# A change to a kernel

A Trainium2 kernel in Tile for eight cores. Each change is traced through the code before it is run; then its result is given, and at the end why.

## The inputs

From the reference program:

~~~python
kernel_name = 'mk_conv_preact_d2_conv_nchw192_r2_4ca40f'
~~~

The reference program's inputs, by name, type and shape, before any split over the cores:

~~~text
x: bfloat16 [4, 96, 128, 128]
L0_conv_ln_w: bfloat16 [96]
L0_conv_ln_b: bfloat16 [96]
L0_conv_q_w: bfloat16 [96, 96]
L0_conv_q_dw: bfloat16 [96, 1, 3, 3]
L0_conv_kv_w: bfloat16 [48, 96]
L0_conv_kv_dw: bfloat16 [48, 1, 3, 3]
L0_conv_proj_w: bfloat16 [96, 96]
L0_conv_temperature: bfloat16 [8, 1, 1]
L1_conv_w1: bfloat16 [96, 96, 1, 1]
L1_conv_w3: bfloat16 [96, 96, 3, 3]
L1_conv_w5: bfloat16 [96, 96, 5, 5]
L1_conv_wd: bfloat16 [96, 96, 3, 3]
L1_conv_wf: bfloat16 [96, 384, 1, 1]
~~~

## The kernel

This version passes the check below.

~~~python
import numpy as np
import concourse.bass as bass
import concourse.tile as tile
from concourse import mybir
from concourse.libnrt import (
    PhysicalAddress,
    get_dma_mask_from_physical,
    logical_to_physical_core_id,
)
from contextlib import ExitStack
BF = mybir.dt.bfloat16
F32 = mybir.dt.float32
ALU = mybir.AluOpType
AF = mybir.ActivationFunctionType
AX = mybir.AxisListType
ENG = mybir.EngineType
PSUM = bass.MemoryType.PSUM
C = 96
W = 128
HR = 64
GROUPS = [list(range(8))]
PROD = ((2, ((10, 5),)), (3, ((2, 6), (6, 7))), (0, ((0, 0), (11, 3))), (1, ((4, 2), (8, 4))))
NW = 8
UNITS = [(r, 8) for r in range(0, 56, 8)] + [(56, 4), (60, 4)]
ZW = 250
def input_shard_spec():
    return {"x": (("core_a", "core_b"), None, None, None)}
def _consts():
    import ml_dtypes
    bf = ml_dtypes.bfloat16
    gm = np.zeros((128, 2, 128), np.float32)
    for j in range(2):
        for p in range(128):
            c = (p if p < 96 else p - 32) if j == 0 else p % 64
            gm[c // 3 * 3 : c // 3 * 3 + 3, j, p] = 1.0 / (3 * 16384)
    gm = gm.reshape(128, 256)
    cen = np.zeros((128, 96), np.float32)
    cen[:96] = np.eye(96) - 1.0 / 96
    kid = np.zeros((128, 24), np.float32)
    kid[96:120] = np.eye(24)
    neg = np.zeros((128, 24), np.float32)
    neg[:48, 12:] = -1e30
    neg[48:96, :12] = -1e30
    rowm = np.zeros((128, 4), np.float32)
    for p in range(128):
        rowm[p, p // 32] = 1.0
    f32c = np.concatenate([gm, cen, kid, neg, rowm], axis=1)
    ident = np.eye(128, dtype=np.float32).astype(bf)
    selb = np.zeros((8, 1024 + 96), np.float32)
    for r in range(8):
        selb[r, r * 128 : r * 128 + 96] = 1.0
        selb[r, 1024 + r * 12 : 1024 + r * 12 + 12] = 1.0
    mask = np.zeros((8, 128, 2), np.float32)
    ones = np.zeros((8, 70, 130), np.float32)
    for r in range(8):
        mask[r, :, 0] = r % 2
        mask[r, :, 1] = 1 - r % 2
        ones[r, :, 1:129] = 1.0
        if r % 2 == 0:
            ones[r, :3] = 0.0
        else:
            ones[r, 67:] = 0.0
    return f32c, ident, selb.astype(bf), mask, ones.astype(bf)
def kernel(tc, ins, outs):
    nc = tc.nc
    V, S, T, P = nc.vector, nc.scalar, nc.tensor, nc.gpsimd
    x, out = ins["x"], outs[0]
    f32c_np, ident_np, selb_np, mask_np, ones_np = _consts()
    f32c_d = nc.inline_tensor(f32c_np, name="f32c")
    ident_d = nc.inline_tensor(ident_np, name="identc")
    selb_d = nc.inline_tensor(selb_np, name="selbc")
    mask_d = nc.inline_tensor(mask_np, name="maskc")
    ones_d = nc.inline_tensor(ones_np, name="onesc")
    pid = nc.sync.partition_id()
    half = pid % 2
    with ExitStack() as es:
        per = es.enter_context(tc.sbuf_pool(name="per", bufs=1))
        f32c = per.tile([128, 404], F32, name="f32c_t")
        ident = per.tile([128, 128], BF, name="ident")
        maskt = per.tile([128, 2], F32, name="mask_t")
        XA = per.tile([C, 68, 132], BF, name="XA")
        Wc = per.tile([128, 4, NW, C], BF, name="Wc")
        g2 = per.tile([128, 2, 2], F32, name="g2")
        nm2 = per.tile([C, 1], F32, name="nm2")
        eps5 = per.tile([128, 1], F32, name="eps5")
        Wp = per.tile([C, 2, NW, C], BF, name="Wp")
        MT = per.tile([128, 4, 128], BF, name="MT")
        VC = per.tile([128, 17, W], BF, name="VC")
        X = per.tile([C, 70, W], BF, name="X")
        gm = f32c[0:96, 0:256]
        cen = f32c[0:96, 256:352]
        kid = f32c[:, 352:376]
        negm = f32c[0:96, 376:400]
        rowm = f32c[:, 400:404]
        ps = es.enter_context(tc.tile_pool(name="ps", bufs=1, space=PSUM))
        def pa(name):
            return ps.tile([128, 2, 512], F32, name=name, tag="pa", bufs=2)
        def pb(name):
            return ps.tile([128, 512], F32, name=name, tag="pb", bufs=2)
        def pc(name):
            return ps.tile([128, 512], F32, name=name, tag="pc", bufs=1)
        acc = ps.tile([128, 512], F32, name="acc", tag="acc", bufs=1)
        ee = ExitStack()
        bufs = {}
        ea = ee.enter_context(tc.sbuf_pool(name="early", bufs=1))
        XR = ea.tile([128, 35, 2, 130], BF, name="XR")
        for tag, shape, n in (("TT", [128, 4, 4, 130], 3), ("g", [C, 8, W], 2), ("sq", [C, 8, W], 2)):
            for i in range(n):
                bufs[tag, i] = ea.tile(shape, BF, name=f"{tag}b{i}")
        VP = ea.tile([128, 68, 32], BF, name="VP")
        Z = ea.tile([128, HR, ZW], BF, name="Z")
        selb = ea.tile([8, 1120], BF, name="selb")
        sel = selb[:, 0:1024].rearrange("r (y c) -> r y c", y=8)
        sel8 = selb[:, 1024:1120]
        onesb = ea.tile([128, 1], BF, name="onesb")
        onesf = ea.tile([128, 96], F32, name="onesf")
        qw = ea.tile([C, C], BF, name="qw")
        kw = ea.tile([24, C], BF, name="kw")
        vw = ea.tile([24, C], BF, name="vw")
        dwb = ea.tile([97, 144, 9], BF, name="dwb")
        lnc = ea.tile([C, 2], BF, name="lnc")
        pw = ea.tile([C, C], BF, name="pw")
        tmp8 = ea.tile([8, 1], BF, name="tmp8")
        w1 = ea.tile([C, C], BF, name="w1")
        w3 = ea.tile([C, C, 9], BF, name="w3")
        w5 = ea.tile([C, C, 25], BF, name="w5")
        wd = ea.tile([C, C, 9], BF, name="wd")
        wf = ea.tile([C, 4 * C], BF, name="wf")
        dj = ea.tile([128, 4], F32, name="dj")
        V.memset(eps5[:], 1e-5)
        S.activation(dj[:, 0:1], eps5[:], AF.Sqrt)
        V.memset(onesb[:], 1.0)
        V.memset(XR[96:128], 0.0)
        V.memset(XR[0:96, :, :, 0:1], 0.0)
        V.memset(XR[0:96, :, :, 129:130], 0.0)
        xi = x[0]
        sp, aq = nc.sync, nc.scalar
        def flat2(ap):
            return ap.rearrange("c o a b -> (c o a b)")
        for k in range(4):
            sp.dma_start(out=X[:, 3 + 16 * k : 19 + 16 * k, :], in_=xi[:, bass.ds(half * 64 + 16 * k, 16), :])
        aq.dma_start(out=ident[:], in_=ident_d[:, :])
        aq.dma_start(out=qw[:], in_=ins["L0_conv_q_w"][:, :])
        aq.dma_start(out=kw[:], in_=ins["L0_conv_kv_w"][0:24, :])
        aq.dma_start(out=vw[:], in_=ins["L0_conv_kv_w"][24:48, :])
        aq.dma_start(out=lnc[:, 0:1], in_=ins["L0_conv_ln_w"][:].unsqueeze(1))
        aq.dma_start(out=lnc[:, 1:2], in_=ins["L0_conv_ln_b"][:].unsqueeze(1))
        aq.dma_start(out=f32c[:], in_=f32c_d[:, :])
        kvd = ins["L0_conv_kv_dw"]
        P.dma_start(out=dwb[:, 24:120, :].rearrange("p o t -> p (o t)"), in_=flat2(ins["L0_conv_q_dw"][:, :, :, :]).partition_broadcast(97))
        P.dma_start(out=dwb[:, 0:24, :].rearrange("p o t -> p (o t)"), in_=flat2(kvd[24:48, :, :, :]).partition_broadcast(97))
        P.dma_start(out=dwb[:, 120:144, :].rearrange("p o t -> p (o t)"), in_=flat2(kvd[0:24, :, :, :]).partition_broadcast(97))
        P.dma_start(out=selb[:], in_=selb_d[:, :])
        sp.dma_start(out=X[:, 0:3, :], in_=xi[:, bass.ds(half * 61, 3), :])
        sp.dma_start(out=X[:, 67:70, :], in_=xi[:, bass.ds(half * 61 + 64, 3), :])
        sp.dma_start(out=maskt[:], in_=mask_d[bass.ds(pid, 1), :, :].rearrange("o p m -> (o p) m"))
        sp.dma_start(
            out=XR[96:97].rearrange("p s t w -> p (s t w)"),
            in_=ones_d[bass.ds(pid, 1), :, :].rearrange("o h w -> o (h w)"),
        )
        sp.dma_start(out=wf[:], in_=ins["L1_conv_wf"][:, :, :, :].rearrange("o m a b -> o (m a b)"))
        sp.dma_start(out=w5[:], in_=ins["L1_conv_w5"][:, :, :, :].rearrange("o m a b -> o m (a b)"))
        sp.dma_start(out=w3[:], in_=ins["L1_conv_w3"][:, :, :, :].rearrange("o m a b -> o m (a b)"))
        sp.dma_start(out=wd[:], in_=ins["L1_conv_wd"][:, :, :, :].rearrange("o m a b -> o m (a b)"))
        sp.dma_start(out=w1[:], in_=ins["L1_conv_w1"][:, :, :, :].rearrange("o m a b -> o (m a b)"))
        sp.dma_start(out=pw[:], in_=ins["L0_conv_proj_w"][:, :])
        sp.dma_start(out=tmp8[:], in_=ins["L0_conv_temperature"][:, :, :].rearrange("h a b -> h (a b)"))
        def x_pixels(g):
            t = pa(f"xt{g}")
            for r in range(8):
                T.matmul(t[:, r // 4, (r % 4) * C : (r % 4 + 1) * C], lhsT=X[:, 3 + 8 * g + r, :], rhs=ident[0:C, 0:C], start=True, stop=True)
            S.copy(
                Z[:, 8 * g : 8 * g + 8, 0:C].rearrange("p (b r) c -> p b r c", b=2),
                t[:, :, 0 : 4 * C].rearrange("p b (r c) -> p b r c", r=4),
            )
        V.memset(Z[:, :, 96:97], 1.0)
        bst = ea.tile([C, 8, 6], F32, name="bst")
        for g in range(8):
            if g % 2 == 0:
                x_pixels(g)
                for r in range(8 * g, 8 * g + 8):
                    T.matmul(acc[0:96, 256:353], lhsT=Z[:, r, 0:C], rhs=Z[:, r, 0:97], start=(r == 0), stop=(r == 55))
            else:
                for q in range(2):
                    V.bn_stats(bst[:, g - 1 + q, :], X[:, 3 + 8 * g + 4 * q : 7 + 8 * g + 4 * q, :].rearrange("c h w -> c (h w)"))
        mv = ea.tile([C, 2], F32, name="mv")
        V.bn_aggr(mv[:], bst[:].rearrange("c k s -> c (k s)"))
        E1 = ea.tile([C, 2], F32, name="E1")
        R1 = ea.tile([C, 2], F32, name="R1")
        sx = ea.tile([C, 2], F32, name="sx")
        junk = ea.tile([128, 128], F32, name="junk")
        ex2 = ea.tile([C, 1], F32, name="ex2")
        own2 = ea.tile([C, 1], F32, name="own2")
        V.scalar_tensor_tensor(ex2[:], mv[:, 0:1], mv[:, 0:1], mv[:, 1:2], ALU.mult, ALU.add)
        V.scalar_tensor_tensor(junk[0:96, 0:96], acc[0:96, 256:352], 1.0, ident[0:96, 0:96], ALU.mult, ALU.mult, accum_out=own2[:])
        V.scalar_tensor_tensor(E1[:, 0:1], mv[:, 0:1], 4096.0, acc[0:96, 352:353], ALU.mult, ALU.add)
        V.scalar_tensor_tensor(E1[:, 1:2], ex2[:], 4096.0, own2[:], ALU.mult, ALU.add)
        def swap(dst, src, stream):
            with tc.collective(replica_groups=GROUPS, stream=stream, shared_outs=[dst], sems=1) as cc:
                for arm in tc.SwitchCoreId([ENG.Pool], n=128):
                    peer = logical_to_physical_core_id(arm.logical ^ 1)
                    pa_ = PhysicalAddress.from_phys(peer)
                    mask = get_dma_mask_from_physical(arm.pa.phys, peer)
                    cc.remote_dma(dst, src, remote_sem=cc.sems[0], pid=pa_.pnc, routing_id=pa_.rid, dma_engine_mask=mask)
                cc.wait_inc(cc.sems[0], 16, acquire=[dst])
        swap(R1[:], E1[:], "stats")
        V.tensor_tensor(sx[:], E1[:], R1[:], ALU.add)
        def group_norm(dst, sums, n, name):
            t = pb(name)
            for j in range(n):
                T.matmul(t[:, 2 * j : 2 * j + 2], lhsT=gm[:, j * 128 : (j + 1) * 128], rhs=sums, start=True, stop=True)
            tv = t[:, 0 : 2 * n].rearrange("p (j s) -> p j s", s=2)
            V.tensor_copy(dst[:, :, 0:1], tv[:, :, 0:1])
            nv = ea.tile([128, n, 1], F32, name=name + "v")
            nw = ea.tile([128, n, 1], F32, name=name + "w")
            V.tensor_tensor(nw[:], dst[:, :, 0:1], dst[:, :, 0:1], ALU.mult)
            V.tensor_tensor(nv[:], tv[:, :, 1:2], nw[:], ALU.subtract)
            V.tensor_scalar(nv[:], nv[:], 0.0, None, ALU.max)
            S.activation(nv[:], nv[:], AF.Sqrt, bias=eps5[:])
            V.reciprocal(dst[:, :, 1:2], nv[:])
        g1 = ea.tile([128, 1, 2], F32, name="g1")
        group_norm(g1, sx[:], 1, "gn1")
        b1 = ea.tile([C, 1], F32, name="b1")
        V.scalar_tensor_tensor(b1[:], g1[0:96, 0, 0:1], -1.0, g1[0:96, 0, 1:2], ALU.mult, ALU.mult)
        lnf = ea.tile([C, 2], F32, name="lnf")
        P.tensor_copy(lnf[:], lnc[:])
        L = ea.tile([C, 97], F32, name="L")
        P.tensor_scalar(L[:, 0:96], cen, lnf[:, 0:1], None, ALU.mult)
        P.tensor_copy(L[:, 96:97], lnf[:, 1:2])
        t = pb("wtp")
        T.matmul(t[0:96, 0:24], lhsT=vw[:], rhs=ident[0:24, 0:24], start=True, stop=True)
        T.matmul(t[0:96, 24:120], lhsT=qw[:], rhs=ident[0:96, 0:96], start=True, stop=True)
        T.matmul(t[0:96, 120:144], lhsT=kw[:], rhs=ident[0:24, 0:24], start=True, stop=True)
        WTf = ea.tile([C, 144], F32, name="WTf")
        S.copy(WTf[:], t[0:96, 0:144])
        t = pb("wat")
        T.matmul(t[0:97, 0:144], lhsT=L[:], rhs=WTf[:], start=True, stop=True)
        waT = ea.tile([97, 2, 144], F32, name="waT")
        for n, sc in enumerate((1.0, 0.5)):
            S.activation(waT[:, n, :], t[0:97, 0:144], AF.Copy, scale=sc)
        W12 = ea.tile([128, 4, 3, 144], BF, name="W12")
        P.memset(W12[96:128], 0.0)
        dwv = dwb[:].rearrange("p o (y x) -> p y x o", y=3)
        dws = ea.tile([97, 3, 3, 144], F32, name="dws")
        def wab(n):
            return waT[:, n : n + 1, :].to_broadcast([97, 3, 144])
        P.tensor_tensor(dws[:, 0], dwv[:, 0], dwv[:, 2], ALU.add)
        P.tensor_tensor(dws[:, 1], dws[:, 0], dwv[:, 1], ALU.add)
        P.tensor_tensor(dws[:, 2], dws[:, 0], dwv[:, 1], ALU.subtract)
        P.tensor_tensor(W12[0:97, 0], dwv[:, 0], wab(0), ALU.mult)
        P.tensor_tensor(W12[0:97, 1], dws[:, 1], wab(1), ALU.mult)
        P.tensor_tensor(W12[0:97, 2], dws[:, 2], wab(1), ALU.mult)
        P.tensor_tensor(W12[0:97, 3], dwv[:, 2], wab(0), ALU.mult)
        P.memset(Z[:, :, 241:250], 0.0)
        P.memset(VP[:, :, 24:32], 0.0)
        P.memset(MT[:, :, 96:128], 0.0)
        P.memset(XA[:, :, 0:2], 0.0)
        P.memset(XA[:, :, 130:132], 0.0)
        def ln_chunk(k):
            i0, n = (8 * k - 2, 8) if k else (0, 6)
            g = bufs["g", k % 2]
            sq = bufs["sq", k % 2]
            V.tensor_scalar(g[:, 0:n, :], X[:, i0 : i0 + n, :], g1[0:96, 0, 1:2], b1[:], ALU.mult, ALU.add)
            S.activation(sq[:, 0:n, :], g[:, 0:n, :], AF.Square)
            yield
            st = misc[:, 16 * (k % 2) : 16 + 16 * (k % 2)]
            for r in range(n):
                T.matmul(st[:, r : r + 1], lhsT=g[:, r, :], rhs=onesb[0:96, :], start=True, stop=True)
                T.matmul(st[:, n + r : n + r + 1], lhsT=sq[:, r, :], rhs=onesb[0:96, :], start=True, stop=True)
            s2 = ea.tile([128, 16], F32, name=f"s2{k}", tag="s2", bufs=2)
            va = ea.tile([128, 8], F32, name=f"va{k}", tag="va", bufs=2)
            mm = ea.tile([128, 8], F32, name=f"mm{k}", tag="mm", bufs=2)
            rr = ea.tile([128, 8], BF, name=f"rr{k}", tag="rr", bufs=2)
            V.tensor_scalar(s2[:, 0 : 2 * n], st[:, 0 : 2 * n], 1.0 / 96, None, ALU.mult)
            V.tensor_tensor(mm[:, 0:n], s2[:, 0:n], s2[:, 0:n], ALU.mult)
            V.tensor_tensor(va[:, 0:n], s2[:, n : 2 * n], mm[:, 0:n], ALU.subtract)
            V.tensor_scalar(va[:, 0:n], va[:, 0:n], 0.0, None, ALU.max)
            S.activation(va[:, 0:n], va[:, 0:n], AF.Sqrt, bias=eps5[:])
            with nc.allow_low_precision("scale of bf16 data"):
                V.reciprocal(rr[:, 0:n], va[:, 0:n])
            if k == 0:
                V.tensor_scalar(rr[:, 0:3], rr[:, 0:3], maskt[:, 0:1], None, ALU.mult)
            if k == 8:
                V.tensor_scalar(rr[:, 5:8], rr[:, 5:8], maskt[:, 1:2], None, ALU.mult)
            yield
            rt = misc[0:8, 128:256]
            T.matmul(rt[0:n], lhsT=rr[:, 0:n], rhs=ident[:], start=True, stop=True)
            rts = ea.tile([8, 128], BF, name=f"rts{k}", tag="rts", bufs=2)
            S.copy(rts[0:n, :], rt[0:n])
            yield
            for q in range(0, n, 4):
                m = min(4, n - q)
                bc = pb(f"bc{k}_{q}")
                for r in range(m):
                    T.matmul(bc[:, r * W : (r + 1) * W], lhsT=sel[0:n, q + r, :], rhs=rts[0:n, :], start=True, stop=True)
                V.tensor_tensor(
                    XR[0:96, (i0 + q) // 2 : (i0 + q + m) // 2, :, 1:129],
                    bc[0:96, 0 : m * W].rearrange("p (s t w) -> p s t w", t=2, w=W),
                    g[:, q : q + m, :].rearrange("p (s t) w -> p s t w", t=2),
                    ALU.mult,
                )
            r0, r1 = (4 * k - 2, 4 * k + 2) if k else (0, 2)
            n = r1 - r0
            TT = bufs["TT", k % 3]
            E0, E1 = XR[:, r0:r1, 0, :], XR[:, r0 + 1 : r1 + 1, 0, :]
            O0, O1 = XR[:, r0:r1, 1, :], XR[:, r0 + 1 : r1 + 1, 1, :]
            (V if k == 0 else P).tensor_tensor(TT[:, 0, 0:n, :], E0, E1, ALU.subtract)
            V.tensor_tensor(TT[:, 1, 0:n, :], O0, E1, ALU.add)
            V.tensor_tensor(TT[:, 2, 0:n, :], E1, O0, ALU.subtract)
            (V if k == 0 else P).tensor_tensor(TT[:, 3, 0:n, :], O1, O0, ALU.subtract)
            for r in range(r0, r1):
                pairs[r] = (TT, r - r0)
            yield
        pairs = {}
        def grams(r):
            if r in (0, 33):
                return
            for i in (2 * r - 2, 2 * r - 1):
                T.matmul(acc[:, 0:120], lhsT=Z[:, i, 121:249], rhs=Z[:, i, 121:241], start=(i == 0), stop=(i == 63), skip_group_check=True)
                T.matmul(acc[:, 128:153], lhsT=Z[:, i, 0:128], rhs=Z[:, i, 96:121], start=False, stop=(i == 63), skip_group_check=True)
        def qkv_pair(r):
            TT, i = pairs.pop(r)
            halo = r == 0 or r == 33
            n = 24 if halo else 144
            A = pa(f"A{r}")
            for comp, b, o in ((1, 1, 0), (2, 1, n), (0, 0, 0), (3, 0, n)):
                for dx in range(3):
                    T.matmul(A[:, b, o : o + n], lhsT=TT[:, comp, i, dx : dx + W], rhs=W12[:, comp, dx, 0:n], start=(dx == 0), stop=(dx == 2))
            ev = ea.tile([128, 4, 144], BF, name=f"ev{r}", tag="ev", bufs=3)
            uw = ea.tile([128, 2, 144], BF, name=f"uw{r}", tag="uw", bufs=3)
            S.copy(
                ev[:, :, 0:n].rearrange("p (b t) c -> p b t c", b=2),
                A[:, :, 0 : 2 * n].rearrange("p b (t c) -> p b t c", t=2),
            )
            V.tensor_tensor(uw[:, 0, 0:n], ev[:, 2, 0:n], ev[:, 3, 0:n], ALU.add)
            V.tensor_tensor(uw[:, 1, 0:n], ev[:, 2, 0:n], ev[:, 3, 0:n], ALU.subtract)
            h = 2 * r - 2
            dst = VP[:, 2 * r : 2 * r + 2, 0:24] if halo else Z[:, h : h + 2, 97:241]
            V.tensor_tensor(dst, ev[:, 0:2, 0:n], uw[:, :, 0:n], ALU.add)
            if not halo:
                P.tensor_copy(VP[:, 2 * r : 2 * r + 2, 0:24], Z[:, h : h + 2, 97:121])
        vdone = [0]
        def vt(upto):
            while 2 * vdone[0] + 2 <= upto:
                g0 = vdone[0]
                m = 2 if 2 * g0 + 4 <= upto else 1
                t = misc[:, 256:512]
                for i in range(m):
                    T.matmul(t[:, i * W : (i + 1) * W], lhsT=VP[:, 4 * (g0 + i) : 4 * (g0 + i) + 4, :].rearrange("p r c -> p (r c)"), rhs=ident[:], start=True, stop=True)
                S.copy(VC[:, g0 : g0 + m, :].rearrange("p g w -> p (g w)"), t[:, 0 : m * W])
                vdone[0] += m
        wfT = ea.tile([C, 4, C], BF, name="wfT")
        Wc0 = ea.tile([128, 4, NW, C], F32, name="Wc0")
        Wx = ea.tile([C, 2, NW, C], F32, name="Wx")
        def l1_weights(dx):
            if dx == 0:
                t = pb("wft")
                for b in range(4):
                    T.matmul(t[0:96, b * C : (b + 1) * C], lhsT=wf[:, b * C : (b + 1) * C], rhs=ident[0:C, 0:C], start=True, stop=True)
                S.copy(wfT[:], t[0:96, 0:384].rearrange("p (b c) -> p b c", b=4))
            t = pb(f"weff{dx}")
            for dy in range(5):
                terms = [(w5[:, :, dy * 5 + dx], 2)]
                if 1 <= dy <= 3 and 1 <= dx <= 3:
                    terms.append((w3[:, :, (dy - 1) * 3 + dx - 1], 1))
                if dy % 2 == 0 and dx % 2 == 0:
                    terms.append((wd[:, :, (dy // 2) * 3 + dx // 2], 3))
                if dy == 2 and dx == 2:
                    terms.append((w1[:], 0))
                for n, (wt, b) in enumerate(terms):
                    T.matmul(t[0:96, dy * C : (dy + 1) * C], lhsT=wt, rhs=wfT[:, b, :], start=(n == 0), stop=(n == len(terms) - 1))
            dst = Wx[:, dx - 3] if dx >= 3 else Wc0[0:96, dx]
            S.copy(dst[:, 0:5, :], t[0:96, 0 : 5 * C].rearrange("p (y c) -> p y c", y=5))
            hv = ea.tile([C, 3, C], F32, name=f"hv{dx}", tag="hv", bufs=2)
            P.tensor_tensor(hv[:, 2, :], dst[:, 0, :], dst[:, 2, :], ALU.add)
            P.tensor_tensor(hv[:, 0, :], hv[:, 2, :], dst[:, 1, :], ALU.add)
            P.tensor_tensor(hv[:, 1, :], hv[:, 2, :], dst[:, 1, :], ALU.subtract)
            P.tensor_scalar(dst[:, 5:7, :], hv[:, 0:2, :], 0.5, None, ALU.mult)
            P.tensor_tensor(dst[:, 7, :], dst[:, 4, :], dst[:, 3, :], ALU.subtract)
            if dx >= 3:
                nc.sync.dma_start(out=Wc0[96:128, dx - 3], in_=Wx[64:96, dx - 3])
                nc.sync.dma_start(out=Wc0[64 * (dx - 3) : 64 * (dx - 2), 3], in_=Wx[0:64, dx - 3])
        projT = ea.tile([C, C], BF, name="projT")
        temp = ea.tile([C, 1], F32, name="temp")
        def prep_misc():
            t = pb("prt")
            T.matmul(t[0:96, 0:96], lhsT=pw[:], rhs=ident[0:C, 0:C], start=True, stop=True)
            T.matmul(t[0:96, 96:97], lhsT=sel8, rhs=tmp8[:], start=True, stop=True)
            S.copy(projT[:], t[0:96, 0:96])
            S.copy(temp[:], t[0:96, 96:97])
            P.memset(onesf[:], 1.0)
        misc = pc("misc")
        lns = [ln_chunk(k) for k in range(9)]
        for _ in range(4):
            next(lns[0])
        next(lns[1])
        next(lns[1])
        for k in range(9):
            rs = range(4 * k - 2, 4 * k + 2) if k else range(0, 2)
            for n, r in enumerate(rs):
                qkv_pair(r)
                if k == 0:
                    next(lns[1])
                    if n == 1:
                        next(lns[2])
                elif k < 8:
                    if n == 0:
                        next(lns[k + 1])
                    elif n == 1:
                        next(lns[k + 1])
                    elif n == 2:
                        next(lns[k + 1])
                    elif k < 7:
                        next(lns[k + 2])
                if r >= 2:
                    grams(r - 2)
            if k >= 1:
                vt(rs[0])
            if k % 2 == 0 and k < 8:
                x_pixels(k + 1)
            if 1 <= k <= 5:
                l1_weights(k - 1)
            if k == 6:
                prep_misc()
        grams(32)
        grams(33)
        vt(34)
        EX = ea.tile([128, 50], F32, name="EX")
        RX = ea.tile([128, 50], F32, name="RX")
        V.memset(EX[:], 0.0)
        V.tensor_copy(EX[:, 0:24], acc[:, 96:120])
        V.scalar_tensor_tensor(junk[0:120, 0:120], acc[0:120, 0:120], 1.0, ident[0:120, 0:120], ALU.mult, ALU.mult, accum_out=EX[0:120, 24:25])
        V.tensor_copy(EX[:, 25:50], acc[:, 128:153])
        swap(RX[:], EX[:], "pair")
        SS = ea.tile([128, 50], F32, name="SS")
        V.tensor_tensor(SS[:], EX[:], RX[:], ALU.add)
        kd = ea.tile([128, 24], F32, name="kd")
        V.tensor_scalar(kd[96:120, :], kid[96:120, :], SS[96:120, 24:25], None, ALU.mult)
        t = pc("skk")
        T.matmul(t[0:96, 0:24], lhsT=onesf[96:120, 0:96], rhs=kd[96:120, :], start=True, stop=True)
        nrm = ea.tile([C, 25], F32, name="nrm")
        V.tensor_scalar(nrm[:, 24:25], SS[0:96, 24:25], 1e-24, None, ALU.max)
        V.tensor_scalar(nrm[:, 0:24], t[0:96, 0:24], 1e-24, None, ALU.max)
        S.activation(nrm[:], nrm[:], AF.Sqrt)
        S.activation(dj[0:96, 1:2], nrm[:, 24:25], AF.Exp, scale=0.0)
        inv = ea.tile([C, 25], F32, name="inv")
        V.reciprocal(inv[:], nrm[:])
        V.tensor_tensor(inv[:, 24:25], inv[:, 24:25], temp[:], ALU.mult)
        z = ea.tile([C, 24], F32, name="z")
        V.scalar_tensor_tensor(z[:], SS[0:96, 0:24], inv[:, 24:25], inv[:, 0:24], ALU.mult, ALU.mult)
        V.tensor_tensor(z[:], z[:], negm, ALU.add)
        mx = ea.tile([C, 1], F32, name="mx")
        V.tensor_reduce(mx[:], z[:], AX.X, ALU.max, negate=True)
        pe = ea.tile([C, 24], F32, name="pe")
        sm = ea.tile([C, 1], F32, name="sm")
        S.activation(pe[:], z[:], AF.Exp, bias=mx[:], accum_out=sm[:])
        ism = ea.tile([C, 1], F32, name="ism")
        V.reciprocal(ism[:], sm[:])
        AB = ea.tile([C, 4, 32], BF, name="AB")
        AS = ea.tile([C, 128], BF, name="AS")
        P.memset(AB[:], 0.0)
        P.memset(AS[:], 0.0)
        V.tensor_scalar(AB[:, :, 0:24], pe[:].unsqueeze(1).to_broadcast([C, 4, 24]), ism[:], None, ALU.mult)
        V.tensor_scalar(AS[:, 97:121], pe[:], ism[:], None, ALU.mult)
        t = pc("mt")
        T.matmul(t[:, 0:96], lhsT=AB[:].rearrange("c r j -> c (r j)"), rhs=projT[:], start=True, stop=True)
        T.matmul(t[:, 128:224], lhsT=AS[:], rhs=projT[:], start=True, stop=True)
        T.matmul(t[0:96, 256:280], lhsT=projT[:], rhs=AB[:, 0, 0:24], start=True, stop=True)
        MTs = ea.tile([128, C], F32, name="MTs")
        S.copy(MTs[96:128, :], t[96:128, 128:224])
        Mo = ea.tile([C, 24], F32, name="Mo")
        S.copy(Mo[:], t[0:96, 256:280])
        S.activation(dj[0:96, 2:3], Mo[:, 0:1], AF.Sqrt, scale=0.0)
        for r in range(4):
            V.tensor_scalar(MT[:, r, 0:96], t[:, 0:96], rowm[:, r : r + 1], None, ALU.mult)
        t = pb("ms")
        T.matmul(t[0:96, 0:25], lhsT=MTs[96:121, :], rhs=SS[96:121, 25:50], start=True, stop=True)
        sums = ea.tile([C, 2], F32, name="sums")
        u = ea.tile([C, 24], F32, name="u")
        du = ea.tile([C, 1], F32, name="du")
        V.scalar_tensor_tensor(u[:], SS[0:96, 26:50], 2.0, t[0:96, 1:25], ALU.mult, ALU.add)
        V.tensor_tensor(sums[:, 0:1], sx[:, 0:1], t[0:96, 0:1], ALU.add)
        V.scalar_tensor_tensor(junk[0:96, 0:24], u[:], 1.0, Mo[:], ALU.mult, ALU.mult, accum_out=du[:])
        V.tensor_tensor(sums[:, 1:2], sx[:, 1:2], du[:], ALU.add)
        group_norm(g2, sums[:], 2, "gn2")
        m2 = g2[0:96, 0, 0:1]
        V.tensor_scalar(nm2[:], m2, -1.0, None, ALU.mult)
        a0, a1 = g2[:, 0, 1:2], g2[:, 1, 1:2]
        S.activation(Wc[:, 0], Wc0[:, 0], AF.Copy, scale=a0)
        V.tensor_scalar(Wp[:, 0], Wx[:, 0], a0[0:96], None, ALU.mult)
        P.tensor_scalar(Wc[0:96, 2], Wc0[0:96, 2], a0[0:96], None, ALU.mult)
        S.activation(Wc[:, 1], Wc0[:, 1], AF.Copy, scale=a0)
        V.tensor_scalar(Wp[:, 1], Wx[:, 1], a0[0:96], None, ALU.mult)
        S.activation(Wc[:, 3], Wc0[:, 3], AF.Copy, scale=a1)
        ee.close()
        la = es.enter_context(tc.sbuf_pool(name="late", bufs=1))
        XP = XA[:].rearrange("p (s t) w -> p s t w", t=2)
        TAs = {}
        def x1_rows(gq):
            t = ps.tile([128, 512], F32, name=f"x1{gq}", tag="pc" if gq % 2 else "acc", bufs=1)
            for r in range(4):
                T.matmul(t[:, r * W : (r + 1) * W], lhsT=MT[:, r, :], rhs=VC[:, gq, :], start=True, stop=True)
            r0 = 4 * gq
            V.scalar_tensor_tensor(
                XA[:, r0 : r0 + 4, 2:130],
                t[0:96, 0:512].rearrange("p (r w) -> p r w", r=4),
                nm2[:],
                X[:, r0 + 1 : r0 + 5, :],
                ALU.add,
                ALU.add,
            )
            if gq == 0:
                V.tensor_scalar(XA[:, 0:2, 2:130], XA[:, 0:2, 2:130], maskt[0:96, 0:1], None, ALU.mult)
            if gq == 16:
                V.tensor_scalar(XA[:, 66:68, 2:130], XA[:, 66:68, 2:130], maskt[0:96, 1:2], None, ALU.mult)
        def combine(i):
            TA = la.tile([128, 2, 13, 132], BF, name=f"TA{i}", tag="TA", bufs=5)
            TAs[i] = TA
            s = 2 * i
            def E(o, n=2):
                return XP[:, s + o : s + o + n, 0, :]
            def O(o, n=2):
                return XP[:, s + o : s + o + n, 1, :]
            def D(j, n=2):
                return TA[0:96, 0, j : j + n, :]
            G = V if i < 1 else P
            G.tensor_tensor(D(10, 3), O(0, 3), E(1, 3), ALU.add)
            V.tensor_tensor(D(2), E(1), O(0), ALU.subtract)
            V.tensor_copy(D(6), E(2))
            V.tensor_tensor(D(0), E(0), E(1), ALU.subtract)
            P.tensor_tensor(D(4), O(1), O(0), ALU.subtract)
            G.tensor_tensor(D(8), E(2), O(2), ALU.add)
        def widen(i):
            TA = TAs[i]
            f0, f1 = (TA[:, j].rearrange("p i w -> p (i w)") for j in range(2))
            for r0, r1 in ((0, 4), (4, 8), (8, 13)):
                S.copy(f1[0:64, r0 * 132 : r1 * 132], f0[0:64, r0 * 132 : r1 * 132])
            for r0, r1 in ((0, 8), (8, 13)):
                V.tensor_copy(f1[64:128, r0 * 132 : r1 * 132 - 1], f0[0:64, r0 * 132 + 1 : r1 * 132])
            P.dma_start(out=f0[96:128, 0:1713], in_=f0[64:96, 3:1716])
        ys = [la.tile([128, 4 * C + 32], BF, name=f"y{i}") for i in range(3)]
        for y in ys:
            P.memset(y[:, 4 * C :], 0.0)
        gath = [
            nc.dram_tensor(f"gath{u}", [C, 7, n * W], BF)[:, :, :] if u < 2 else la.tile([C, 7, n * W], BF, name=f"gath{u}")[:]
            for u, (_, n) in enumerate(UNITS)
        ]
        def conv(i):
            TA = TAs.pop(i)
            ev = la.tile([128, 4, 2, C], BF, name=f"cev{i}", tag="cev", bufs=2)
            uw = la.tile([128, 2, 2, C], BF, name=f"cuw{i}", tag="cuw", bufs=2)
            t = pa(f"cv{i}")
            for pr in range(2):
                r = pr
                for blk, prods in PROD:
                    n, last = 0, (5 if i == 0 else 4) * len(prods) - 1
                    for i0, w in prods:
                        for j in range(5 if i == 0 else 4):
                            if j < 3:
                                kk = 96 if i == 0 or j == 2 else 128
                                lhsT, rhs = TA[0:kk, 0, i0 + r, j : j + W], Wc[0:kk, j, w, :]
                            elif i == 0:
                                lhsT, rhs = TA[0:96, 0, i0 + r, j : j + W], Wp[:, j - 3, w, :]
                            else:
                                lhsT, rhs = TA[:, 1, i0 + r, 3 : 3 + W], Wc[:, 3, w, :]
                            T.matmul(
                                t[:, pr, blk * C : (blk + 1) * C],
                                lhsT=lhsT,
                                rhs=rhs,
                                start=(n == 0),
                                stop=(n == last),
                            )
                            n += 1
                S.copy(ev[:, :, pr, :], t[:, pr, 0 : 4 * C].rearrange("p (b c) -> p b c", b=4))
            V.tensor_tensor(uw[:, 0], ev[:, 2], ev[:, 3], ALU.add)
            V.tensor_tensor(uw[:, 1], ev[:, 2], ev[:, 3], ALU.subtract)
            V.tensor_tensor(
                ys[i % 3][:, 0 : 4 * C],
                ev[:, 0:2].rearrange("p t r c -> p (t r c)"),
                uw[:].rearrange("p t r c -> p (t r c)"),
                ALU.add,
            )
        def finish(i):
            tt = pb(f"yt{i}")
            for r in range(4):
                b = (r % 2) * 2 + r // 2
                T.matmul(tt[:, r * W : (r + 1) * W], lhsT=ys[i % 3][:, b * C : b * C + 128], rhs=ident[:], start=True, stop=True)
            u = max(n for n, (r0, _) in enumerate(UNITS) if r0 <= 4 * i)
            o = 4 * i - UNITS[u][0]
            V.scalar_tensor_tensor(
                X[:, 4 * i : 4 * i + 4, :],
                tt[0:96, 0:512].rearrange("p (r w) -> p r w", r=4),
                m2,
                XA[:, 4 * i + 2 : 4 * i + 6, 2:130],
                ALU.add,
                ALU.add,
            )
            if o + 4 == UNITS[u][1]:
                ship(u)
        with tc.collective(replica_groups=GROUPS, shared_outs=gath, sems=len(UNITS)) as cc:
            def ship(u):
                for arm in tc.SwitchCoreId([ENG.Pool, ENG.SP], n=128):
                    rank = arm.logical % 8
                    base = arm.logical - rank
                    dst = logical_to_physical_core_id(base)
                    pa_ = PhysicalAddress.from_phys(dst)
                    flat = X[:, UNITS[u][0] : sum(UNITS[u]), :].rearrange("c h w -> c (h w)")
                    if rank != 0:
                        mask = get_dma_mask_from_physical(arm.pa.phys, dst)
                        cc.remote_dma(gath[u][:, rank - 1], flat, remote_sem=cc.sems[u], pid=pa_.pnc, routing_id=pa_.rid, dma_engine_mask=mask)
                    else:
                        if u == 0:
                            cc.wait_entry_barrier(synchronizes=[gath[0]])
                        tot = sum(
                            get_dma_mask_from_physical(logical_to_physical_core_id(base + s), dst).bit_count()
                            for s in range(1, 8)
                        )
                        p0, p1 = UNITS[u][0] * W, sum(UNITS[u]) * W
                        def dst_of(b):
                            return out[b].rearrange("c (f h) w -> c f (h w)", f=2)[:, :, p0:p1]
                        nc.sync.dma_start(out=dst_of(0)[:, 0], in_=flat)
                        cc.wait_inc(cc.sems[u], tot, acquire=[gath[u]])
                        nc.sync.dma_start(out=dst_of(0)[:, 1], in_=gath[u][:, 0])
                        for b in range(1, 4):
                            nc.sync.dma_start(out=dst_of(b), in_=gath[u][:, 2 * b - 1 : 2 * b + 1])
            x1_rows(0)
            for i in range(4):
                x1_rows(i + 1)
                combine(i)
                if i >= 2:
                    widen(i - 1)
            for i in range(16):
                conv(i)
                if i >= 1:
                    finish(i - 1)
                if i + 3 < 16:
                    widen(i + 3)
                if i + 5 < 17:
                    x1_rows(i + 5)
                if i + 4 < 16:
                    combine(i + 4)
            finish(15)
~~~

## The check

Each version is built for the chip and then run in the instruction-level simulator with its race detector on. The run must end, and the outputs must be finite and agree with the reference within bounds. A version can fail by a data race, a semaphore race, a deadlock, NaN or inf, wrong values, a read of memory that it has not written, or a refusal by the build. The simulator fills memory that was never written with NaN and refuses most reads of bytes that still belong to an earlier tile. Tile gives a tile its slot at its first write; tiles of one tag take their slots in the order in which the code first writes them, while other ready work may be reordered; a deadlock over slots is found when the kernel is built. The race detector takes semaphore waits and drains, with what follows from them, as order. Queue order serves between TensorE's matmuls and transposes, except in the row-tile case below; on another engine it does not order a compute instruction's write after an earlier compute instruction's read, whatever the distance. It also counts as data races, when nothing orders them, two engines on one PSUM bank and 32-partition quadrant, reads included; two matmuls from different row tiles of one tiling mode into one bank and quadrant; and two Pool instructions in which different Q7 cores both read or both write the same 16 partitions, the cores being counted from each operand's start partition. A wait on an engine's compute instruction covers its earlier compute instructions. Most reads of SBUF or PSUM bytes last written under another tensor's name are refused, padding included.

## Change 1, to the kernel above

~~~diff
--- before.py
+++ after.py
@@ -61,6 +61,14 @@
         else:
             ones[r, 67:] = 0.0
     return f32c, ident, selb.astype(bf), mask, ones.astype(bf)
+class _InOrder:
+    def __init__(self, tc, eng):
+        self.tc, self.eng = tc, eng
+    def __getattr__(self, name):
+        call = getattr(self.eng, name)
+        def run(*args, **kwargs):
+            return self.tc.keep_in_program_order(call(*args, **kwargs))
+        return run
 def kernel(tc, ins, outs):
     nc = tc.nc
     V, S, T, P = nc.vector, nc.scalar, nc.tensor, nc.gpsimd
@@ -494,14 +502,15 @@
         S.activation(Wc[:, 3], Wc0[:, 3], AF.Copy, scale=a1)
         ee.close()
         la = es.enter_context(tc.sbuf_pool(name="late", bufs=1))
+        oV, oS, oT, oP = (_InOrder(tc, e) for e in (V, S, T, P))
         XP = XA[:].rearrange("p (s t) w -> p s t w", t=2)
         TAs = {}
         def x1_rows(gq):
             t = ps.tile([128, 512], F32, name=f"x1{gq}", tag="pc" if gq % 2 else "acc", bufs=1)
             for r in range(4):
-                T.matmul(t[:, r * W : (r + 1) * W], lhsT=MT[:, r, :], rhs=VC[:, gq, :], start=True, stop=True)
+                oT.matmul(t[:, r * W : (r + 1) * W], lhsT=MT[:, r, :], rhs=VC[:, gq, :], start=True, stop=True)
             r0 = 4 * gq
-            V.scalar_tensor_tensor(
+            oV.scalar_tensor_tensor(
                 XA[:, r0 : r0 + 4, 2:130],
                 t[0:96, 0:512].rearrange("p (r w) -> p r w", r=4),
                 nm2[:],
@@ -510,9 +519,9 @@
                 ALU.add,
             )
             if gq == 0:
-                V.tensor_scalar(XA[:, 0:2, 2:130], XA[:, 0:2, 2:130], maskt[0:96, 0:1], None, ALU.mult)
+                oV.tensor_scalar(XA[:, 0:2, 2:130], XA[:, 0:2, 2:130], maskt[0:96, 0:1], None, ALU.mult)
             if gq == 16:
-                V.tensor_scalar(XA[:, 66:68, 2:130], XA[:, 66:68, 2:130], maskt[0:96, 1:2], None, ALU.mult)
+                oV.tensor_scalar(XA[:, 66:68, 2:130], XA[:, 66:68, 2:130], maskt[0:96, 1:2], None, ALU.mult)
         def combine(i):
             TA = la.tile([128, 2, 13, 132], BF, name=f"TA{i}", tag="TA", bufs=5)
             TAs[i] = TA
@@ -523,21 +532,22 @@
                 return XP[:, s + o : s + o + n, 1, :]
             def D(j, n=2):
                 return TA[0:96, 0, j : j + n, :]
-            G = V if i < 1 else P
+            G = oV if i < 1 else oP
             G.tensor_tensor(D(10, 3), O(0, 3), E(1, 3), ALU.add)
-            V.tensor_tensor(D(2), E(1), O(0), ALU.subtract)
-            V.tensor_copy(D(6), E(2))
-            V.tensor_tensor(D(0), E(0), E(1), ALU.subtract)
-            P.tensor_tensor(D(4), O(1), O(0), ALU.subtract)
+            oV.tensor_tensor(D(2), E(1), O(0), ALU.subtract)
+            oV.tensor_copy(D(6), E(2))
+            oV.tensor_tensor(D(0), E(0), E(1), ALU.subtract)
+            oP.tensor_tensor(D(4), O(1), O(0), ALU.subtract)
             G.tensor_tensor(D(8), E(2), O(2), ALU.add)
-        def widen(i):
+        def widen(i, part):
             TA = TAs[i]
             f0, f1 = (TA[:, j].rearrange("p i w -> p (i w)") for j in range(2))
-            for r0, r1 in ((0, 4), (4, 8), (8, 13)):
-                S.copy(f1[0:64, r0 * 132 : r1 * 132], f0[0:64, r0 * 132 : r1 * 132])
-            for r0, r1 in ((0, 8), (8, 13)):
-                V.tensor_copy(f1[64:128, r0 * 132 : r1 * 132 - 1], f0[0:64, r0 * 132 + 1 : r1 * 132])
-            P.dma_start(out=f0[96:128, 0:1713], in_=f0[64:96, 3:1716])
+            if part == 0:
+                oS.dma_start(out=f0[96:128, 0:1713], in_=f0[64:96, 3:1716])
+                for r0, r1 in ((0, 8), (8, 13)):
+                    oV.tensor_copy(f1[64:128, r0 * 132 : r1 * 132 - 1], f0[0:64, r0 * 132 + 1 : r1 * 132])
+            for r0, r1 in ((0, 4), (4, 8)) if part == 0 else ((8, 13),):
+                oS.copy(f1[0:64, r0 * 132 : r1 * 132], f0[0:64, r0 * 132 : r1 * 132])
         ys = [la.tile([128, 4 * C + 32], BF, name=f"y{i}") for i in range(3)]
         for y in ys:
             P.memset(y[:, 4 * C :], 0.0)
@@ -545,36 +555,42 @@
             nc.dram_tensor(f"gath{u}", [C, 7, n * W], BF)[:, :, :] if u < 2 else la.tile([C, 7, n * W], BF, name=f"gath{u}")[:]
             for u, (_, n) in enumerate(UNITS)
         ]
-        def conv(i):
-            TA = TAs.pop(i)
-            ev = la.tile([128, 4, 2, C], BF, name=f"cev{i}", tag="cev", bufs=2)
-            uw = la.tile([128, 2, 2, C], BF, name=f"cuw{i}", tag="cuw", bufs=2)
-            t = pa(f"cv{i}")
-            for pr in range(2):
-                r = pr
-                for blk, prods in PROD:
-                    n, last = 0, (5 if i == 0 else 4) * len(prods) - 1
-                    for i0, w in prods:
-                        for j in range(5 if i == 0 else 4):
-                            if j < 3:
-                                kk = 96 if i == 0 or j == 2 else 128
-                                lhsT, rhs = TA[0:kk, 0, i0 + r, j : j + W], Wc[0:kk, j, w, :]
-                            elif i == 0:
-                                lhsT, rhs = TA[0:96, 0, i0 + r, j : j + W], Wp[:, j - 3, w, :]
-                            else:
-                                lhsT, rhs = TA[:, 1, i0 + r, 3 : 3 + W], Wc[:, 3, w, :]
-                            T.matmul(
-                                t[:, pr, blk * C : (blk + 1) * C],
-                                lhsT=lhsT,
-                                rhs=rhs,
-                                start=(n == 0),
-                                stop=(n == last),
-                            )
-                            n += 1
-                S.copy(ev[:, :, pr, :], t[:, pr, 0 : 4 * C].rearrange("p (b c) -> p b c", b=4))
-            V.tensor_tensor(uw[:, 0], ev[:, 2], ev[:, 3], ALU.add)
-            V.tensor_tensor(uw[:, 1], ev[:, 2], ev[:, 3], ALU.subtract)
-            V.tensor_tensor(
+        convs = {}
+        def conv(i, pr):
+            TA = TAs[i]
+            if pr == 0:
+                convs[i] = (
+                    la.tile([128, 4, 2, C], BF, name=f"cev{i}", tag="cev", bufs=2),
+                    la.tile([128, 2, 2, C], BF, name=f"cuw{i}", tag="cuw", bufs=2),
+                    pa(f"cv{i}"),
+                )
+            ev, uw, t = convs[i]
+            r = pr
+            for blk, prods in PROD:
+                n, last = 0, (5 if i == 0 else 4) * len(prods) - 1
+                for i0, w in prods:
+                    for j in range(5 if i == 0 else 4):
+                        if j < 3:
+                            kk = 96 if i == 0 or j == 2 else 128
+                            lhsT, rhs = TA[0:kk, 0, i0 + r, j : j + W], Wc[0:kk, j, w, :]
+                        elif i == 0:
+                            lhsT, rhs = TA[0:96, 0, i0 + r, j : j + W], Wp[:, j - 3, w, :]
+                        else:
+                            lhsT, rhs = TA[:, 1, i0 + r, 3 : 3 + W], Wc[:, 3, w, :]
+                        oT.matmul(
+                            t[:, pr, blk * C : (blk + 1) * C],
+                            lhsT=lhsT,
+                            rhs=rhs,
+                            start=(n == 0),
+                            stop=(n == last),
+                        )
+                        n += 1
+            oS.copy(ev[:, :, pr, :], t[:, pr, 0 : 4 * C].rearrange("p (b c) -> p b c", b=4))
+        def inverse(i):
+            ev, uw, _ = convs.pop(i)
+            oV.tensor_tensor(uw[:, 0], ev[:, 2], ev[:, 3], ALU.add)
+            oV.tensor_tensor(uw[:, 1], ev[:, 2], ev[:, 3], ALU.subtract)
+            oV.tensor_tensor(
                 ys[i % 3][:, 0 : 4 * C],
                 ev[:, 0:2].rearrange("p t r c -> p (t r c)"),
                 uw[:].rearrange("p t r c -> p (t r c)"),
@@ -584,10 +600,10 @@
             tt = pb(f"yt{i}")
             for r in range(4):
                 b = (r % 2) * 2 + r // 2
-                T.matmul(tt[:, r * W : (r + 1) * W], lhsT=ys[i % 3][:, b * C : b * C + 128], rhs=ident[:], start=True, stop=True)
+                oT.matmul(tt[:, r * W : (r + 1) * W], lhsT=ys[i % 3][:, b * C : b * C + 128], rhs=ident[:], start=True, stop=True)
             u = max(n for n, (r0, _) in enumerate(UNITS) if r0 <= 4 * i)
             o = 4 * i - UNITS[u][0]
-            V.scalar_tensor_tensor(
+            oV.scalar_tensor_tensor(
                 X[:, 4 * i : 4 * i + 4, :],
                 tt[0:96, 0:512].rearrange("p (r w) -> p r w", r=4),
                 m2,
@@ -628,15 +644,23 @@
                 x1_rows(i + 1)
                 combine(i)
                 if i >= 2:
-                    widen(i - 1)
-            for i in range(16):
-                conv(i)
+                    widen(i - 1, 0)
+                    widen(i - 1, 1)
+            for i in range(17):
+                if i >= 2:
+                    finish(i - 2)
+                if i + 3 < 16:
+                    widen(i + 3, 0)
+                if i < 16:
+                    conv(i, 0)
                 if i >= 1:
-                    finish(i - 1)
+                    inverse(i - 1)
+                if i + 4 < 16:
+                    combine(i + 4)
                 if i + 3 < 16:
-                    widen(i + 3)
+                    widen(i + 3, 1)
                 if i + 5 < 17:
                     x1_rows(i + 5)
-                if i + 4 < 16:
-                    combine(i + 4)
+                if i < 16:
+                    conv(i, 1)
             finish(15)
~~~

### Trace

1. Hunks in order.
- `_InOrder`: forwards each call of an engine to `tc.keep_in_program_order`; no memory.
- `oV, oS, oT, oP`: wrapped Vector, Scalar, Tensor and Pool.
- `x1_rows`: same operands through `oT` and `oV`; touches PSUM tags `pc`/`acc`, `XA`, `X`.
- `combine`: same six operations, wrapped; reads `XA`, writes `TA` partitions 0:96.
- `widen(i, part)`: the DMA moves from Pool to Scalar; part 0 is the DMA, the two Vector copies and two Scalar copies; part 1 is the last Scalar copy.
- `conv(i, pr)` and `inverse(i)`: the old `conv` is cut into two rows and a Vector tail; `cev`, `cuw`, `pa` tiles live in `convs`.
- `finish`: wrapped.
- Driver: 17 trips, new order of calls.

2. `_InOrder`. Each wrapped call returns an instruction, which is passed on to the context method. The printed lines leave out that method's body; whether it orders per engine or overall cannot be read here. Either way it holds the order in which the code writes the instructions, so that order must itself be sound. The following steps trace it.

3. Call coverage in the driver. `finish(i - 2)` for i = 2..16 gives 0..14, and the trailing `finish(15)` gives 15. `inverse(i - 1)` for i = 1..16 gives 0..15. `conv(i, 0)` and `conv(i, 1)` run for 0..15. `widen` gets 1 and 2 in the prologue (i = 2, 3) and 3..15 in the loop, both parts; conv 0 uses the five-tap path without widening. Nothing is missing or doubled.

4. Slots of `TA` (`bufs=5`). The prologue makes TA0..TA3. Trip 0 makes TA4 in the fifth slot. Trip 1 makes TA5 in the slot of TA0, whose last reader is `conv(0, 1)`, written at the end of trip 0. Trip 11 makes TA15 over TA10, last read by `conv(10, 1)` in trip 10. Every release comes earlier in program order, so in-order issue has no cycle here. Dropping `TAs.pop` only keeps a Python reference.

5. Slots of `cev`, `cuw`, `pa` (two each). `conv(2, 0)` in trip 2 takes the slot of cev0, whose last reader `inverse(0)` was written in trip 1. The `cuw` slot is first written by `inverse(2)` in trip 3, after `inverse(0)`. The `pa` tile of conv 2 replaces that of conv 0, last read by the Scalar copy of `conv(0, 1)`. These wait backwards only.

6. `ys`, three buffers. Trip 3 runs `finish(1)` on ys1, then `inverse(2)` writes ys2. `finish(0)`, the reader of ys0, was in trip 2, and `inverse(3)` writes ys0 in trip 4. `finish(15)` reads ys0 after `inverse(15)` in trip 16. The values match their readers.

7. `widen` on the Scalar queue. `oS.dma_start(out=f0[96:128, 0:1713], in_=f0[64:96, 3:1716])` copies bf16 to bf16 without transpose. The Trainium skill's DMA page (DMA: Bandwidth & Descriptors) ties cast and accumulate to the Pool queue, and a plain copy may be issued from ACT. Its source, all 13 rows of partitions 64:96, comes from `combine(i+3)`, which is one trip earlier (TA3 from the prologue). The copy of rows 8:13 in part 1 lands before `conv(i+3)`, three trips on. No read is left open.

8. `conv` PSUM. `pr` picks `t[:, pr, ...]`, and a `[128, 2, 512]` fp32 tile gives each `pr` one 2 KiB bank. The Scalar copy after row 0 reads bank 0 while row 1 writes bank 1. Each group still opens and closes before the next, with `start=(n == 0)` and `stop=(n == last)`. All matmuls start at partition 0, so row tiles do not mix.

9. `x1_rows` against `combine`. Does `combine(i + 4)` still find its rows in `XA`? The old trip wrote `x1_rows(i + 5)` first and `combine(i + 4)` second. The new trip writes `combine(i + 4)` first, then `widen(i + 3, 1)`, then `x1_rows(i + 5)`.
- Rows read: `s = 2 * i`; `O(2)` takes pairs s+2 and s+3 at t = 1, rows 4i+5 and 4i+7; `E(2)` takes rows 4i+4 and 4i+6.
- Rows written: `x1_rows(gq)` fills `XA[:, 4*gq : 4*gq+4, 2:130]`.
- So `combine(c)` needs `x1_rows(c + 1)`.

10. By hand. In the prologue `x1_rows(0)` and then `x1_rows(i + 1)` for i = 0..3 fill groups 0..4, rows 0..19. `combine(3)` reads at most row 19, so the prologue is sound.

Trip 0 of the loop: `widen(3, 0)`, `conv(0, 0)`, `combine(4)`. There s = 8: `E(2)` reads rows 20 and 22, `O(2)` reads rows 21 and 23, and `E(1, 3)` reads rows 18, 20 and 22. Rows 20..23 are written by `x1_rows(5)`, further down in the same trip. A mid trip repeats it: trip 6 runs `combine(10)`, reading rows 44..47, before `x1_rows(11)`. In trip 11 `combine(15)` reads rows 64..67 before `x1_rows(16)`.

11. Could anything else have filled those bytes? `XA` sits in pool `per` with one buffer and is written elsewhere only by `P.memset(XA[:, :, 0:2], 0.0)` and `P.memset(XA[:, :, 130:132], 0.0)`. Columns 2:130 of rows 20..23 have no writer before `combine(4)`. Dependency tracking orders a read after earlier-written writes; here the write stands later, so it becomes a write after a read, and is made to wait for `combine(4)`. No reordering can rescue it, and no race is left either, since the order is enforced the wrong way round.

12. `finish` and `ship`. `finish` reads `XA` rows 4i+2..4i+5, long written; it writes `X` rows 4i..4i+3, while the later `x1_rows` read higher rows. `ship` still follows the last `finish` of each unit, with its waits and semaphores unaltered.

13. Weighing. Slots, banks and semaphores close. The fault is certain on every schedule: `combine(4)` on Pool and Vector reads rows 20..23 of `XA`, columns 2:130, before their first write. The simulator's fill there is NaN, so NaN in the `TA` tiles would follow, but the unwritten read is the cause and comes first. Forecast: the version will fail by a read of memory never written, with a NaN report as the nearest alternative label.

Verdict before the run: it reads memory that it has not written, or goes out of bounds (chance of passing: 3 in 100).

### Result

The version read memory that it had not written, or went out of bounds.

~~~text
concourse.bass_interp.WorkerFailure: Worker process crashed during simulation: 1 (exit code 1), 2 (exit code 1), 3 (exit code 1), 4 (exit code 1)
Worker 1 raised RuntimeError: Attempt to read data for sbuf tensor XA_102 (id: 9) accessed memory that's partially uninitialized
(The other workers' errors are in this exception's `raised`, and on stderr.)
~~~

## Trying a fix

Steps 9 to 11 found this fault. Worker 1's `XA_102` (id 9) is the tile `XA`; the message names no rows, and the first unwritten ones are 20..23 of `combine(4)`. The other workers' errors are not printed. The prologue already writes `x1_rows(i + 1)` before `combine(i)`.

~~~diff
--- before.py
+++ after.py
@@ -656,10 +656,10 @@
                 if i >= 1:
                     inverse(i - 1)
-                if i + 4 < 16:
-                    combine(i + 4)
                 if i + 3 < 16:
                     widen(i + 3, 1)
                 if i + 5 < 17:
                     x1_rows(i + 5)
+                if i + 4 < 16:
+                    combine(i + 4)
                 if i < 16:
                     conv(i, 1)
~~~

`x1_rows(i + 5)` now fills rows 4i+20..4i+23 before `combine(i + 4)` reads rows up to 4i+23, and the mask of group 16 also precedes `combine(15)`. `TA(i + 4)` still replaces `TA(i - 1)`, last read one trip earlier, and no tile is added. What remains is a second fault that the early crash hid, perhaps in the kept order or the Scalar DMA; none was found, so a pass is likely. Chance of passing: 88 in 100.

The patched version passed the check.

The run confirms that moving `combine(i + 4)` below `x1_rows(i + 5)` cures the fault; the patched version was not run on a chip. The loop keeps its split `conv`, `inverse` and Scalar DMA. Given up is the place of `combine(i + 4)` ahead of `widen(i + 3, 1)` and `x1_rows(i + 5)`. By the same rule, moving `x1_rows(i + 5)` above `combine(i + 4)` would also put the writer first. The second fault that the forecast allowed for did not show.

## Why change 1 failed

The deciding rule, from the check's statement and the code, is that most reads of a tile's bytes need a writer of those bytes earlier in the program. The original driver wrote `x1_rows(i + 5)` above `combine(i + 4)`, and that protected these lines. On a chip `combine(4)` would take whatever bytes stood in those rows, and the convolution would be wrong; chip run: not run.

The trace in hindsight. Steps 9 and 10 decided it, and their row counts hold, those of trips 6 and 11 included. Step 11 ruled out another writer.

Step 2 rested on left-out lines, the body of `keep_in_program_order`. The patched version still calls that method and passed, so the method did not stand in the way of a pass; what it does inside stays unread, and this cause did not need it. The NaN alternative in step 13 is settled: the simulator refused the read itself. The patched version keeps `oS.dma_start`, the split `conv` and `inverse`, and the same `TA`, `cev` and `ys` rings, so the closures of steps 4 to 8 fit its pass.

To carry over. When a software-pipelined driver loop has its calls reordered, recompute which rows each consumer reads and which producer call has already been written above it, for the first trip and for every trip where the offsets or guards differ. Dependencies follow the written order, so a producer moved below its reader becomes a write after a read.
